# Transformer block: distance-based causal attention and a binary-weight feed-forward network

A Trainium2 kernel in raw Bass, and a series of changes to it. Each change is traced through the code, then its result is given.

The kernel runs a transformer block over batches of 512 tokens by 256 features, so `NT` is 4 and `ND` is 2. Each engine has its own instruction stream: a preamble prepares the weights and the attention of the first batches, and `body(n, ...)` then overlaps the feed-forward layers of batch `n` with the attention of batch `n + 1`. The Tensor engine writes PSUM banks `fbank`, `mbank` and `coord_bank`, which the Scalar and Vector engines read, among other things to form the high and low parts of matmul operands. The Pool engine masks the probabilities, computes reciprocal roots and adds `v_bias` to the kept input, while the sync queue moves most of the data. All order between engines comes from counting semaphores, each raised by `then_inc` and awaited by `wait_ge`.

## The inputs

The reference program's inputs, by name, type and shape:

~~~text
L0_attn_x: float32 [8, 512, 256]
L0_attn_wq: float32 [256, 256]
L0_attn_bq: float32 [256]
L0_attn_wk: float32 [256, 256]
L0_attn_bk: float32 [256]
L0_attn_wv: float32 [256, 256]
L0_attn_bv: float32 [256]
L0_attn_wo: float32 [256, 256]
L0_attn_bo: float32 [256]
L0_attn_w3d: float32 [3, 256]
L0_attn_b3d: float32 [3]
L0_ffn_k0: bool [512, 1024]
L0_ffn_k1: bool [1024, 1024]
L0_ffn_k2: bool [1024, 256]
L0_ffn_s0: float32 []
L0_ffn_s1: float32 []
L0_ffn_s2: float32 []
~~~

## The kernel

This version passes the check below. Parts that the changes do not touch are left out, as marked.

~~~python
from contextlib import ExitStack
import concourse.bass as bass
from concourse import mybir
ALU = mybir.AluOpType
ACT = mybir.ActivationFunctionType
F32 = mybir.dt.float32
F16 = mybir.dt.float16
BF16 = mybir.dt.bfloat16
U8 = mybir.dt.uint8
I32 = mybir.dt.int32
AX_X = mybir.AxisListType.X
P = 128
HEADS = 16
EPS = 1e-5
TINY = 2.0 ** -100
XN_SCALE = 2.0 ** 10
W0_SCALE = 2.0 ** -4
W1_SCALE = 2.0 ** -10
OUT_SCALE = 2.0 ** 4 * 4.0
W_SCALE = 2.0 ** 14
V_SCALE = 2.0 ** 6
E_SCALE = 2.0 ** 15
FBANKS = 3
def block_kernel(nc, x, wv, bv, wo, bo, w3d, b3d, k0, k1, k2, s0, s1, s2, out):
    BATCHES, SEQ, D = x.shape
    FF = k1.shape[0]
    NT = SEQ // P
    ND = D // P
    NF = FF // P
    COORDS = w3d.shape[0]
    PARTS = 3
    SCORE_SCALE = 1.0 / (D // HEADS) ** 0.5
    USES = 2 * NF + NT // 2
    VC = D + COORDS
    ROW = [sum(SEQ - j * P for j in range(kt)) for kt in range(NT)]
    NS = ROW[-1] + SEQ - (NT - 1) * P
    NS_OPS = NT * COORDS
    EARLY = (3, 2)
    W1_ON_POOL = NF - 2
    KEY_ORDER = [*range(1, NT), 0]
    CHUNKS = [(SEQ, NS), (0, SEQ)]
    assert USES % FBANKS == 0 and FF == k0.shape[1] and k0.shape[0] == 2 * D
    with ExitStack() as ctx:
        def sb(name, shape, dt):
            return ctx.enter_context(nc.sbuf_tensor(name, shape, dt))
        def psum(name, shape, dt=F32):
            return ctx.enter_context(nc.psum_tensor(name, shape, dt))
        def sem(name):
            return ctx.enter_context(nc.semaphore(name))
# ... lines 50 to 207 left out
        def squares_before(i):
            return i * NS_OPS - len(EARLY)
        def tokens(dram, i):
            return dram[i].rearrange("(t p) d -> p t d", p=P)
        def spread(vector):
            return vector.rearrange("(a n) -> a n", a=1).to_broadcast([P, vector.shape[0]])
        @block.sync
        def _(sp):
            def load_x(i):
                if not (isinstance(i, int) and i == 0):
                    sp.wait_ge(xn1_done, i * NT)
                sp.dma_start(x_in[:, :, :], tokens(x, i)).then_inc(x_loaded, 16)
            def load_keep(i):
                if not (isinstance(i, int) and i == 0):
                    sp.wait_ge(biased, i * NT)
                sp.dma_start(x_keep[:, :, :], tokens(x, i)).then_inc(keep_loaded, 16)
            def move_x1(i):
                sp.dma_start(x1_cur[:, :, :], x1_new[:, :, :]).then_inc(x1_moved, 16)
            def store_y(n):
                for half in range(2):
                    sp.wait_ge(bank_free, n * USES + 2 * NF + half + 1 + FBANKS)
                    t = 2 * half
                    sp.dma_start(tokens(out, n)[:, t:t + 2, :], y[:, t:t + 2, :]).then_inc(y_stored, 16)
# ... lines 231 to 233 left out
            for j, s in enumerate((s0, s1, s2)):
                sp.dma_start(scales[:, j:j + 1], spread(s)).then_inc(scales_loaded, 16)
            sp.dma_start(bo_wide[:, :], spread(bo)).then_inc(rows_loaded, 16)
            sp.dma_start(k1_bits[:, :, :], k1.rearrange("(c p) f -> p c f", p=P)).then_inc(k1_loaded, 16)
            sp.dma_start(k0_bits[:, :, :], k0.rearrange("(c p) f -> p c f", p=P)).then_inc(k0_loaded, 16)
# ... lines 239 to 245 left out
            def body(n, keep, ahead):
                if ahead:
                    load_x(n + 3)
                if keep:
                    load_keep(n + 2)
                store_y(n)
                sp.wait_ge(y_stored, n * 32 + 32)
                sp.wait_ge(x1_done, n * NT + 2 * NT)
                move_x1(n + 1)
# ... lines 255 to 261 left out
        def _(pool):
            def rstd1_of(i):
                pool.wait_ge(ve1_done, i * 1 + 1)
                nc.gpsimd.tensor_tensor(rstd1[:, :], ve1[:, :], neg_half[:, :], ALU.pow).then_inc(rstd1_done, 1)
            def rstd2_of(i):
                pool.wait_ge(ve2_done, i * 1 + 1)
                nc.gpsimd.tensor_tensor(rstd2[:, :], ve2[:, :], neg_half[:, :], ALU.pow).then_inc(rstd2_done, 1)
            def mask(i):
                for kt in KEY_ORDER:
                    pool.wait_ge(exp_done, i * 2 + (2 if kt == 0 else 1))
                    diagonal = probs[:, ROW[kt]:ROW[kt] + P]
                    nc.gpsimd.tensor_tensor(diagonal, diagonal, causal[:, :], ALU.mult).then_inc(masked, 1)
            def bias_x(i):
                pool.wait_ge(keep_loaded, i * 16 + 16)
                if not (isinstance(i, int) and i == 0):
                    pool.wait_ge(x1_done, i * NT)
                for t in range(NT):
                    nc.gpsimd.tensor_tensor(x_biased[:, t, :], x_keep[:, t, :], v_bias[:, :], ALU.add)\
                        .then_inc(biased, 1)
# ... lines 281 to 300 left out
            for c in range(W1_ON_POOL):
                nc.gpsimd.tensor_scalar(w1[:, c, :], k1_bits[:, c, :], w_factors[:, 1:2], w_factors[:, 2:3],
                                        ALU.mult, ALU.add).then_inc(w1_made, 1)
            pool.wait_ge(k0_loaded, 16)
            for c in range(ND):
                for half, to in enumerate((w0, w0_minus)):
                    nc.gpsimd.tensor_scalar(to[:, c, :], k0_bits[:, half * ND + c, :], w_factors[:, 0:1], 0.0,
                                            ALU.mult, ALU.add).then_inc(w0_scaled, 1)
                pool.wait_ge(w0_scaled, 2 * c + 2)
                nc.gpsimd.tensor_tensor(w0[:, c, :], w0[:, c, :], w0_minus[:, c, :], ALU.subtract)\
                    .then_inc(w0_made, 1)
            rstd1_of(1)
            mask(0)
            pool.wait_ge(v_bias_made, 1)
            bias_x(0)
            pool.wait_ge(k2_loaded, 16)
            for c in range(0, NF, NF // 2):
                nc.gpsimd.tensor_scalar(w2[:, c:c + NF // 2, :], k2_bits[:, c:c + NF // 2, :], 2.0, -1.0,
                                        ALU.mult, ALU.add).then_inc(w2_made, 1)
            rstd2_of(0)
            def body(n, ahead):
                if ahead:
                    rstd1_of(n + 2)
                mask(n + 1)
                bias_x(n + 1)
                rstd2_of(n + 1)
# ... lines 327 to 330 left out
        def _(act):
            def xn1_hi(i, banks=mbank):
                for c in range(ND):
                    act.wait_ge(xn1_turned, i * ND + c + 1)
                    if c == 0 and not (isinstance(i, int) and i == 0):
                        act.wait_ge(v_summed, i * NT)
                    nc.scalar.activation(xn1_t[:, 0, c, :], banks[c][:, :], ACT.Copy).then_inc(xn1_t_hi_done, 1)
            def v_hi(i, t, banks=2 * mbank):
                act.wait_ge(v_summed, i * NT + t + 1)
                if t == 0 and not (isinstance(i, int) and i == 0):
                    act.wait_ge(attn_summed, i * NT)
                nc.scalar.activation(v[:, 0, t, 0:D], banks[t][:, 0:D], ACT.Copy,
                                     scale=V_SCALE / (XN_SCALE * W_SCALE)).then_inc(v_hi_done, 1)
            def pos_t_out(i):
                act.wait_ge(pos_turned, i * 1 + 1)
                if not (isinstance(i, int) and i == 0):
                    act.wait_ge(coords_spread, i * 1)
                pt = mbank[0][0:PARTS * COORDS, 0:SEQ // 2].bitcast(BF16)
                nc.scalar.activation(pos_t[:, :], pt, ACT.Copy).then_inc(pos_t_done, 1)
            def squares(i, kt, coords=range(COORDS)):
                if kt == NT - 1 and 0 in coords:
                    act.wait_ge(coords_spread, i * 1 + 1)
                    act.wait_ge(pos_neg_done, i * 1 + 1)
                    if not (isinstance(i, int) and i == 0):
                        act.wait_ge(sum_xyz_done, i * 2)
                n = SEQ - kt * P
                for c in coords:
                    nc.scalar.activation(square[:, c, ROW[kt]:ROW[kt] + n], coord_bank[c][:, kt * P:SEQ],
                                         ACT.Square, bias=pos_neg[:, kt, c:c + 1]).then_inc(squares_done, 1)
            def distance(i, h):
                act.wait_ge(sum_xyz_done, i * 2 + h + 1)
                a, b = CHUNKS[h]
                nc.scalar.activation(dist[:, a:b], sum_xyz[:, a:b], ACT.Sqrt).then_inc(dist_done, 1)
            def exponent(i, h):
                act.wait_ge(dist_done, i * 2 + h + 1)
                if h == 0 and not (isinstance(i, int) and i == 0):
                    act.wait_ge(probs_done, i * NT)
                a, b = CHUNKS[h]
                nc.scalar.activation(probs[:, a:b], dist[:, a:b], ACT.Exp, scale=-SCORE_SCALE).then_inc(exp_done, 1)
            def probs_high(i):
                for j, kt in enumerate(KEY_ORDER):
                    act.wait_ge(masked, i * NT + j + 1)
                    if j == 0 and not (isinstance(i, int) and i == 0):
                        act.wait_ge(attn_summed, i * NT)
                    row = slice(ROW[kt], ROW[kt] + SEQ - kt * P)
                    nc.scalar.activation(probs_hi[:, row], probs[:, row], ACT.Copy, scale=E_SCALE)\
                        .then_inc(probs_hi_done, 1)
            def h_hi(i):
                for c in range(ND):
                    act.wait_ge(xn2_turned, i * ND + c + 1)
                    nc.scalar.activation(h_t[:, 0, c, :], mbank[c][:, :], ACT.Copy).then_inc(h_hi_done, 1)
            def relu_hi(n, use):
                act.wait_ge(bank_summed, n * USES + use + 1)
                r = r0 if use < NF else r1
                nc.scalar.activation(r[:, 0, use % NF, :], fbank[use % FBANKS][:, :], ACT.Relu)\
                    .then_inc(relu_hi_done, 1)
            act.dma_start(small_rows[0:COORDS * ND, :], w3d.rearrange("c (a p) -> (c a) p", p=P))\
                .then_inc(small_loaded, 16)
            act.dma_start(small_rows[COORDS * ND:, :], bv.rearrange("(a p) -> a p", p=P)).then_inc(small_loaded, 16)
            act.dma_start(b3d_wide[:, :], spread(b3d)).then_inc(rows_loaded, 16)
            for c in range(ND):
                act.wait_ge(wo_turned, c + 1)
                nc.scalar.activation(wo_t[:, c, :], mbank[c][:, 0:D], ACT.Copy).then_inc(wo_t_made, 1)
            xn1_hi(0)
            pos_t_out(0)
            for kt in EARLY:
                squares(0, kt, range(COORDS - 1))
            for c in range(ND):
                act.wait_ge(powers_known, 2)
                nc.scalar.activation(wvo[:, 0, c, 0:D], fbank[1 + c][:, 0:D], ACT.Copy, scale=factors[:, 0, 0:1])\
                    .then_inc(weights_hi_made, 1)
            squares(0, 1, range(COORDS - 1))
            act.wait_ge(early_diff_done, len(EARLY))
            squares(0, 1, range(COORDS - 1, COORDS))
            squares(0, 0)
            distance(0, 0)
            v_hi(0, 0)
            distance(0, 1)
            v_hi(0, 1)
            exponent(0, 0)
            v_hi(0, 2)
            exponent(0, 1)
            v_hi(0, 3)
            probs_high(0)
            xn1_hi(1, early_turn_banks)
            act.wait_ge(k1_loaded, 16)
            act.wait_ge(factors_made, 3)
            for c in range(W1_ON_POOL, NF):
                nc.scalar.activation(w1[:, c, :], k1_bits[:, c, :], ACT.Identity, bias=w_factors[:, 2:3],
                                     scale=w_factors[:, 1:2]).then_inc(w1_made, 1)
            for t in range(NT):
                v_hi(1, t, early_v_banks)
            h_hi(0)
            def body(n, attention, ahead):
                relu_hi(n, 0)
                relu_hi(n, 1)
                if attention:
                    pos_t_out(n + 1)
                relu_hi(n, 2)
                relu_hi(n, 3)
                relu_hi(n, 4)
                for m, c in ((5, 0), (6, 1), (7, 2)):
                    if attention:
                        squares(n + 1, NT - 1, [c])
# ... lines 435 to 465 left out
        def _(dve):
            def moments(i, stats, stats_done, mean, ve, part, part_done, scale, ve_done):
                dve.wait_ge(stats_done, i * NT + NT)
                nc.vector.tensor_tensor(part[:, 0, :], stats[:, :, 1], stats[:, :, 4], ALU.add).then_inc(part_done, 1)
                nc.vector.tensor_tensor(part[:, 1, :], stats[:, :, 1], stats[:, :, 4], ALU.subtract)\
                    .then_inc(part_done, 1)
                nc.vector.scalar_tensor_tensor(out=part[:, 2, :], in0=stats[:, :, 2], scalar=D * EPS,
                                               in1=stats[:, :, 5], op0=ALU.add, op1=ALU.add).then_inc(part_done, 1)
                dve.wait_ge(part_done, i * 5 + 2)
                nc.vector.scalar_tensor_tensor(out=part[:, 3, :], in0=part[:, 1, :], scalar=0.25 * scale,
# ... lines 476 to 478 left out
                nc.vector.scalar_tensor_tensor(out=ve[:, :], in0=part[:, 2, :], scalar=scale / D,
                                               in1=part[:, 3, :], op0=ALU.mult, op1=ALU.add).then_inc(ve_done, 1)
            def ln1(i):
                dve.wait_ge(x_loaded, i * 16 + 16)
                for t in range(NT):
                    nc.vector.bn_stats(stats1[:, t, :], x_in[:, t, :]).then_inc(stats1_done, 1)
                moments(i, stats1, stats1_done, mean1, ve1, part1, part1_done, XN_SCALE ** -2, ve1_done)
            def normalize1(i):
                dve.wait_ge(rstd1_done, i * 1 + 1)
                dve.wait_ge(part1_done, i * 5 + 5)
                if not (isinstance(i, int) and i == 0):
                    dve.wait_ge(xn1_turned, i * ND)
                for t in range(NT):
                    nc.vector.tensor_scalar(xn1[:, t, :], x_in[:, t, :], mean1[:, t:t + 1], rstd1[:, t:t + 1],
                                            ALU.subtract, ALU.mult).then_inc(xn1_done, 1)
            def xn1_lo(i, banks=mbank):
                for c in range(ND):
                    dve.wait_ge(xn1_t_hi_done, i * ND + c + 1)
                    nc.vector.tensor_tensor(xn1_t[:, 1, c, :], banks[c][:, :], xn1_t[:, 0, c, :], ALU.subtract)\
                        .then_inc(xn1_t_done, 1)
            def v_lo(i, t, banks=2 * mbank):
                dve.wait_ge(v_hi_done, i * NT + t + 1)
                nc.vector.scalar_tensor_tensor(out=v[:, 1, t, 0:D], in0=banks[t][:, 0:D],
                                               scalar=V_SCALE / (XN_SCALE * W_SCALE), in1=v[:, 0, t, 0:D],
                                               op0=ALU.mult, op1=ALU.subtract).then_inc(v_done, 1)
            def positions(i, t, sums, spread_bias, tiles):
                if t == 0 and not (isinstance(i, int) and i == 0):
                    dve.wait_ge(squares_done, squares_before(i))
                nc.vector.scalar_tensor_tensor(out=pos[:, t:t + tiles, :], in0=sums, scalar=factors[:, 1, 1:2],
                                               in1=spread_bias, op0=ALU.mult, op1=ALU.add).then_inc(pos_done, tiles)
            def positions_of(i, t, banks=2 * mbank):
                dve.wait_ge(v_summed, i * NT + t + 1)
                positions(i, t, banks[t][:, D:VC], b3d_wide[:, :], 1)
            def split_pos(i):
                dve.wait_ge(pos_done, i * NT + NT)
                nc.vector.tensor_scalar(pos_neg[:, :, :], pos[:, :, :], -1.0, None, ALU.mult).then_inc(pos_neg_done, 1)
                nc.vector.tensor_copy(pos_parts[:, :, 0, :], pos[:, :, :]).then_inc(split_done, 1)
# ... lines 516 to 525 left out
            def early_squares(kt):
                if kt == EARLY[0]:
                    dve.wait_ge(coords_spread, 1)
                row = slice(ROW[kt], ROW[kt] + SEQ - kt * P)
                c = COORDS - 1
                nc.vector.tensor_scalar(early_diff[:, row], coord_bank[c][:, kt * P:SEQ], pos_neg[:, kt, c:c + 1],
                                        None, ALU.add).then_inc(early_diff_done, 1)
                dve.wait_ge(early_diff_done, EARLY.index(kt) + 1)
                nc.vector.tensor_tensor(square[:, c, row], early_diff[:, row], early_diff[:, row], ALU.mult)\
                    .then_inc(early_squares_done, 1)
            def sums(i, h):
                a, b = CHUNKS[h]
                if isinstance(i, int) and i == 0:
                    dve.wait_ge(early_squares_done, len(EARLY))
                dve.wait_ge(squares_done, squares_before(i + 1) - (COORDS if h == 0 else 0))
                nc.vector.scalar_tensor_tensor(out=sum_xy[:, a:b], in0=square[:, 0, a:b], scalar=TINY,
                                               in1=square[:, 1, a:b], op0=ALU.max, op1=ALU.add)\
                    .then_inc(sum_xy_done, 1)
                dve.wait_ge(sum_xy_done, i * 2 + h + 1)
                nc.vector.tensor_tensor(sum_xyz[:, a:b], sum_xy[:, a:b], square[:, 2, a:b], ALU.add)\
                    .then_inc(sum_xyz_done, 1)
            def probs_low(i):
                for j, kt in enumerate(KEY_ORDER):
                    dve.wait_ge(probs_hi_done, i * NT + j + 1)
                    row = slice(ROW[kt], ROW[kt] + SEQ - kt * P)
                    nc.vector.scalar_tensor_tensor(out=probs_lo[:, row], in0=probs[:, row], scalar=E_SCALE,
                                                   in1=probs_hi[:, row], op0=ALU.mult, op1=ALU.subtract)\
                        .then_inc(probs_done, 1)
            def residual(i, t):
                dve.wait_ge(attn_summed, i * NT + t + 1)
                nc.vector.reciprocal(rsum[:, 0, t:t + 1], mbank[t % 2][:, D:D + 1]).then_inc(rsum_done, 1)
                dve.wait_ge(rsum_done, i * 2 * NT + 2 * t + 1)
                nc.vector.tensor_scalar(rsum[:, 1, t:t + 1], rsum[:, 0, t:t + 1], factors[:, 0, 1:2], None, ALU.mult)\
# ... lines 559 to 563 left out
                nc.vector.scalar_tensor_tensor(out=x1_new[:, t, :], in0=mbank[t % 2][:, 0:D],
                                               scalar=rsum[:, 1, t:t + 1], in1=x_biased[:, t, :],
                                               op0=ALU.mult, op1=ALU.add).then_inc(x1_done, 1)
            def ln2_stats(i, t):
                dve.wait_ge(x1_done, i * NT + t + 1)
                nc.vector.bn_stats(stats2[:, t, :], x1_new[:, t, :]).then_inc(stats2_done, 1)
            def ln2_var(i):
                moments(i, stats2, stats2_done, mean2, ve2, part2, part2_done, XN_SCALE ** -2, ve2_done)
            def normalize2(i):
                dve.wait_ge(rstd2_done, i * 1 + 1)
                dve.wait_ge(part2_done, i * 5 + 5)
                if not (isinstance(i, int) and i == 0):
                    dve.wait_ge(xn2_turned, i * ND)
                for t in range(NT):
                    nc.vector.tensor_scalar(xn2[:, t, :], x1_new[:, t, :], mean2[:, t:t + 1], rstd2[:, t:t + 1],
                                            ALU.subtract, ALU.mult).then_inc(xn2_done, 1)
            def h_lo(i):
                for c in range(ND):
                    dve.wait_ge(h_hi_done, i * ND + c + 1)
                    nc.vector.tensor_tensor(h_t[:, 1, c, :], mbank[c][:, :], h_t[:, 0, c, :], ALU.subtract)\
                        .then_inc(h_done, 1)
            def relu_lo(n, use):
                r = r0 if use < NF else r1
                dve.wait_ge(relu_hi_done, n * 2 * NF + use + 1)
                nc.vector.scalar_tensor_tensor(out=r[:, 1, use % NF, :], in0=fbank[use % FBANKS][:, :], scalar=0.0,
                                               in1=r[:, 0, use % NF, :], op0=ALU.max, op1=ALU.subtract)\
                    .then_inc(bank_free, 1)
            def finish(n, half):
                use = 2 * NF + half
                dve.wait_ge(bank_summed, n * USES + use + 1)
                if half == 0:
                    dve.wait_ge(x1_moved, n * 16 + 16)
                t = 2 * half
                z = fbank[use % FBANKS][:, :].rearrange("p (t d) -> p t d", d=D)
                nc.vector.scalar_tensor_tensor(out=y[:, t:t + 2, :], in0=z, scalar=out_factor[:, 1:2],
                                               in1=x1_cur[:, t:t + 2, :], op0=ALU.mult, op1=ALU.add)\
                    .then_inc(bank_free, 1)
            def powers_of(j):
                dve.wait_ge(largest_turned, 2 - j)
                row = largest_row[:, j:j + 1]
                up, down = powers[:, j, 0:1], powers[:, j, 1:2]
                at = (1 - j) * 5
                nc.vector.reduce_max(row, fbank[0][0:1, 0:P], AX_X).then_inc(power_steps, 1)
                dve.wait_ge(power_steps, at + 1)
                nc.vector.tensor_scalar(row, row, TINY, None, ALU.max).then_inc(power_steps, 1)
                dve.wait_ge(power_steps, at + 2)
                nc.vector.tensor_scalar(down.bitcast(I32), row.bitcast(I32), 0xFF << 23, None, ALU.bitwise_and)\
                    .then_inc(power_steps, 1)
                dve.wait_ge(power_steps, at + 3)
                nc.vector.tensor_scalar(up.bitcast(I32), down.bitcast(I32), -1.0, float(254 << 23),
                                        ALU.mult, ALU.add).then_inc(power_steps, 1)
                dve.wait_ge(power_steps, at + 4)
                nc.vector.tensor_scalar(up, up, W_SCALE, None, ALU.mult)
                nc.vector.tensor_scalar(down, down, 1.0 / V_SCALE if j == 0 else 1.0 / (XN_SCALE * W_SCALE), None,
                                        ALU.mult).then_inc(power_steps, 1)
                dve.wait_ge(powers_spread, 2 - j)
                nc.vector.tensor_copy(factors[:, j, :], fbank[0][:, P:P + 2]).then_inc(powers_known, 1)
            nc.vector.memset(ones_row[:, :], 1.0).then_inc(ones_made, 1)
            nc.vector.memset(v[:, 1, :, D:D + 1], 0.0).then_inc(ones_made, 1)
            nc.vector.memset(v[:, 0, :, D:D + 1], 1.0).then_inc(bank_free, FBANKS)
            ln1(0)
            dve.wait_ge(small_turned, 1)
            nc.vector.tensor_copy(small_cols[:, :], fbank[0][:, 0:ND * (COORDS + 1)]).then_inc(small_made, 1)
            dve.wait_ge(small_made, 1)
            nc.vector.tensor_reduce(largest[:, 1:2], small_cols[:, 0:ND * COORDS], AX_X, ALU.max,
# ... lines 629 to 634 left out
            powers_of(1)
            dve.wait_ge(powers_known, 1)
            w3d_in = small_cols[:, 0:ND * COORDS].rearrange("p (c a) -> p a c", a=ND)
            nc.vector.tensor_scalar(wvo[:, 0, :, D:VC], w3d_in, factors[:, 1, 0:1], None, ALU.mult)\
                .then_inc(w3d_made, 1)
            dve.wait_ge(w3d_made, 1)
            nc.vector.scalar_tensor_tensor(out=wvo[:, 1, :, D:VC], in0=w3d_in, scalar=factors[:, 1, 0:1],
                                           in1=wvo[:, 0, :, D:VC], op0=ALU.mult, op1=ALU.subtract)\
                .then_inc(w3d_made, 1)
            dve.wait_ge(scales_loaded, 48)
            nc.vector.tensor_scalar(signs[:, :], scales[:, 0:2], 0.0, 2.0, ALU.is_ge, ALU.mult).then_inc(signs_made, 1)
            dve.wait_ge(signs_made, 1)
            nc.vector.tensor_scalar(signs[:, :], signs[:, :], -1.0, None, ALU.add).then_inc(signs_made, 1)
            dve.wait_ge(signs_made, 2)
            nc.vector.tensor_tensor(magnitudes[:, :], scales[:, 0:2], signs[:, :], ALU.mult).then_inc(signs_made, 1)
            nc.vector.tensor_scalar(w_factors[:, 0:1], signs[:, 0:1], 2.0 * W0_SCALE, None, ALU.mult)\
                .then_inc(factors_made, 1)
            nc.vector.tensor_scalar(w_factors[:, 1:2], signs[:, 1:2], 2.0 * W1_SCALE, None, ALU.mult)\
                .then_inc(factors_made, 1)
            nc.vector.tensor_scalar(w_factors[:, 2:3], signs[:, 1:2], -W1_SCALE, None, ALU.mult)\
                .then_inc(factors_made, 1)
            xn1_lo(0)
            dve.wait_ge(rows_loaded, 32)
            dve.wait_ge(pos_summed, 1)
            positions(0, 0, fbank[0][:, 2 * P:2 * P + NT * COORDS].rearrange("p (t c) -> p t c", c=COORDS),
                      b3d_wide[:, :].rearrange("p (a c) -> p a c", a=1).to_broadcast([P, NT, COORDS]), NT)
            split_pos(0)
            for c in range(ND):
                dve.wait_ge(wvo_summed, c + 1)
                nc.vector.tensor_reduce(largest_of_tile[:, c:c + 1], fbank[1 + c][:, 0:D], AX_X, ALU.max,
                                        apply_absolute_value=True).then_inc(abs_done, 1)
            dve.wait_ge(abs_done, ND)
            nc.vector.reduce_max(largest[:, 0:1], largest_of_tile[:, :], AX_X).then_inc(largest_found, 1)
            powers_of(0)
            dve.wait_ge(wvo_summed, ND + 1)
            nc.vector.tensor_tensor(v_bias[:, :], mbank[1][:, 0:D], bo_wide[:, :], ALU.add)\
                .then_inc(v_bias_made, 1)
            for kt in EARLY:
                early_squares(kt)
            sums(0, 0)
            for c in range(ND):
                dve.wait_ge(weights_hi_made, c + 1)
                nc.vector.scalar_tensor_tensor(out=wvo[:, 1, c, 0:D], in0=fbank[1 + c][:, 0:D],
                                               scalar=factors[:, 0, 0:1], in1=wvo[:, 0, c, 0:D],
                                               op0=ALU.mult, op1=ALU.subtract).then_inc(wvo_made, 1)
            sums(0, 1)
            dve.wait_ge(signs_made, 3)
            nc.vector.scalar_tensor_tensor(out=out_factor[:, 0:1], in0=magnitudes[:, 0:1], scalar=OUT_SCALE,
                                           in1=magnitudes[:, 1:2], op0=ALU.mult, op1=ALU.mult)\
                .then_inc(out_factor_made, 1)
            dve.wait_ge(out_factor_made, 1)
            nc.vector.tensor_tensor(out_factor[:, 1:2], out_factor[:, 0:1], scales[:, 2:3], ALU.mult)\
                .then_inc(out_factor_made, 1)
            dve.wait_ge(out_factor_made, 2)
            ln1(1)
            v_lo(0, 0)
            v_lo(0, 1)
            normalize1(1)
            v_lo(0, 2)
            v_lo(0, 3)
            probs_low(0)
            for t in range(NT):
                residual(0, t)
                ln2_stats(0, t)
                if t == 1:
                    xn1_lo(1, early_turn_banks)
            ln2_var(0)
            for t in range(2):
                v_lo(1, t, early_v_banks)
                positions_of(1, t, early_v_banks)
            normalize2(0)
            for t in range(2, NT):
                v_lo(1, t, early_v_banks)
                positions_of(1, t, early_v_banks)
            h_lo(0)
            split_pos(1)
            def body(n, attention, ahead):
# ... lines 712 to 758 left out
        def _(pe):
            def turn_xn1(i, banks=mbank):
                pe.wait_ge(xn1_done, i * NT + NT)
                for c in range(ND):
                    for t in range(NT):
                        last = nc.tensor.transpose(banks[c][:, t * P:(t + 1) * P], xn1[:, t, c * P:(c + 1) * P],
                                                   ident[:, :])
                    last.then_inc(xn1_turned, 1)
            PASSES = ((0, 0), (0, 1), (1, 0))
            def values(i, t, columns=VC, banks=2 * mbank):
                if t == 0:
                    pe.wait_ge(xn1_t_done, i * ND + ND)
                if banks[t] in banks[:t]:
                    pe.wait_ge(v_done, i * NT + t - 1)
                    if columns > D:
                        pe.wait_ge(pos_done, i * NT + t - 1)
                for c in range(ND):
                    for a, b in PASSES:
                        last = nc.tensor.matmul(banks[t][:, 0:columns], xn1_t[:, a, c, t * P:(t + 1) * P],
                                                wvo[:, b, c, 0:columns], start=(c == 0 and (a, b) == (0, 0)),
                                                stop=(c == ND - 1 and (a, b) == PASSES[-1]))
                last.then_inc(v_summed, 1)
            def turn_pos(i):
                pe.wait_ge(split_done, i * 5 + 5)
                pt = mbank[0][0:PARTS * COORDS, 0:SEQ // 2].bitcast(BF16)
                for t in range(NT):
                    last = nc.tensor.transpose(pt[:, t * P:(t + 1) * P],
                                               pos_parts[:, t].rearrange("p a c -> p (a c)"), identb[:, :])
                last.then_inc(pos_turned, 1)
            def spread_coords(i):
                pe.wait_ge(pos_t_done, i * 1 + 1)
                if not (isinstance(i, int) and i == 0):
                    pe.wait_ge(squares_done, squares_before(i))
                for c in range(COORDS):
                    last = nc.tensor.matmul(coord_bank[c][:, :], pick[:, c, :], pos_t[:, :], start=True, stop=True)
                last.then_inc(coords_spread, 1)
            def attend(i, qt):
                if qt == 0:
                    pe.wait_ge(probs_done, i * NT + NT)
                    pe.wait_ge(v_done, i * NT + NT)
                if qt >= 2:
                    pe.wait_ge(x1_done, i * NT + qt - 1)
                for kt in range(qt + 1):
                    col = ROW[kt] + (qt - kt) * P
                    for a, b in PASSES:
                        e = (probs_hi, probs_lo)[a]
                        last = nc.tensor.matmul(mbank[qt % 2][:, 0:D + 1], e[:, col:col + P], v[:, b, kt, :],
                                                start=(kt == 0 and (a, b) == (0, 0)),
                                                stop=(kt == qt and (a, b) == PASSES[-1]))
                last.then_inc(attn_summed, 1)
            def turn_xn2(i):
                for c in range(ND):
                    for t in range(NT):
                        if c == 0:
                            pe.wait_ge(xn2_done, i * NT + t + 1)
                        last = nc.tensor.transpose(mbank[c][:, t * P:(t + 1) * P], xn2[:, t, c * P:(c + 1) * P],
                                                   ident[:, :])
                    last.then_inc(xn2_turned, 1)
            def hidden(n, use, weights, source, k_tiles):
                m = use % NF
                if m or weights is w0:
                    pe.wait_ge(bank_free, n * USES + use + 1)
                for k in range(k_tiles):
                    if weights is w0 and m == 0:
                        pe.wait_ge(h_done, n * ND + k + 1)
                    if weights is w1 and m == 0:
                        pe.wait_ge(bank_free, n * USES + max(k, use - FBANKS) + 1 + FBANKS)
                    for part in range(2):
                        last = nc.tensor.matmul(fbank[use % FBANKS][:, :], weights[:, k, m * P:(m + 1) * P],
                                                source[:, part, k, :], start=(k == 0 and part == 0),
                                                stop=(k == k_tiles - 1 and part == 1))
                last.then_inc(bank_summed, 1)
            def layer0(n, m):
                hidden(n, m, w0, h_t, ND)
            def layer1(n, m):
                hidden(n, NF + m, w1, r0, NF)
            def layer2(n, half, tiles=(0, 1)):
                use = 2 * NF + half
                if half == 1 and 0 in tiles:
                    pe.wait_ge(bank_free, n * USES + use + 1)
                for s in tiles:
                    t = 2 * half + s
                    for k in range(NF):
                        if half == 0 and s == 0:
                            pe.wait_ge(bank_free, n * USES + NF + max(k, NF - FBANKS) + 1 + FBANKS)
# ... lines 844 to 847 left out
                if 1 in tiles:
                    last.then_inc(bank_summed, 1)
            def turn_largest(j):
                pe.wait_ge(largest_found, 2 - j)
                nc.tensor.transpose(fbank[0][0:1, 0:P], largest[:, j:j + 1], ident[:, :]).then_inc(largest_turned, 1)
            def spread_powers(j):
                pe.wait_ge(power_steps, (2 - j) * 5)
                nc.tensor.matmul(fbank[0][:, P:P + 2], ones_row[:, :], powers[:, j, :], start=True, stop=True)\
                    .then_inc(powers_spread, 1)
            def wvo_tile(c):
                for j in range(ND):
                    last = nc.tensor.matmul(fbank[1 + c][:, 0:D], wv_rows[:, j, c * P:(c + 1) * P], wo_t[:, j, :],
                                            start=(j == 0), stop=(j == ND - 1))
                last.then_inc(wvo_summed, 1)
            pe.wait_ge(ident_made, 1)
            pe.wait_ge(small_loaded, 32)
            nc.tensor.transpose(fbank[0][:, 0:ND * (COORDS + 1)], small_rows[:, :],
                                ident[0:ND * (COORDS + 1), 0:ND * (COORDS + 1)]).then_inc(small_turned, 1)
            pe.wait_ge(wo_loaded, 16)
            for c in range(ND):
                for o in range(ND):
                    last = nc.tensor.transpose(mbank[c][:, o * P:(o + 1) * P], wo_rows[:, o, c * P:(c + 1) * P],
                                               ident[:, :])
                last.then_inc(wo_turned, 1)
            turn_largest(1)
            pe.wait_ge(wo_t_made, ND)
            pe.wait_ge(wv_loaded, 16)
            wvo_tile(0)
            turn_xn1(0)
            pe.wait_ge(ones_made, 2)
            spread_powers(1)
            pe.wait_ge(w3d_made, 2)
            pe.wait_ge(xn1_t_done, ND)
            for t in range(NT):
                at = 2 * P + t * COORDS
                for c in range(ND):
                    for a, b in PASSES:
                        last = nc.tensor.matmul(fbank[0][:, at:at + COORDS], xn1_t[:, a, c, t * P:(t + 1) * P],
                                                wvo[:, b, c, D:VC], start=(c == 0 and (a, b) == (0, 0)),
                                                stop=(c == ND - 1 and (a, b) == PASSES[-1]))
            last.then_inc(pos_summed, 1)
            wvo_tile(1)
            pe.wait_ge(ident_made, 2)
            turn_pos(0)
            turn_largest(0)
            pe.wait_ge(consts_made, 1 + PARTS)
            spread_coords(0)
            spread_powers(0)
            pe.wait_ge(bv_spread, ND)
            for j in range(ND):
                last = nc.tensor.matmul(mbank[1][:, 0:D], bv_wide[:, j, :], wo_t[:, j, :],
                                        start=(j == 0), stop=(j == ND - 1))
            last.then_inc(wvo_summed, 1)
            pe.wait_ge(wvo_made, ND)
            pe.wait_ge(pos_t_done, 1)
            pe.wait_ge(v_bias_made, 1)
            for t in range(NT):
                values(0, t, D)
            turn_xn1(1, early_turn_banks)
            for qt in range(NT):
                attend(0, qt)
            pe.wait_ge(squares_done, squares_before(1))
            pe.wait_ge(early_squares_done, len(EARLY))
            for t in range(NT):
                values(1, t, banks=early_v_banks)
            pe.wait_ge(x1_done, NT)
            turn_xn2(0)
            pe.wait_ge(v_done, 2 * NT)
            pe.wait_ge(pos_done, 2 * NT)
            pe.wait_ge(w0_made, ND)
            pe.wait_ge(w1_made, NF)
            pe.wait_ge(w2_made, 2)
            def body(n, attention, ahead):
                layer0(n, 0)
                layer0(n, 1)
                if attention:
                    turn_pos(n + 1)
                layer0(n, 2)
                layer0(n, 3)
                if attention:
                    spread_coords(n + 1)
                for m in range(4, NF):
                    layer0(n, m)
                for m in range(0, 5):
                    layer1(n, m)
                if attention:
                    attend(n + 1, 0)
                    attend(n + 1, 1)
                layer1(n, 5)
                if attention:
                    attend(n + 1, 2)
                    attend(n + 1, 3)
# ... lines 940 to 962 left out
INPUTS = ["L0_attn_x", "L0_attn_wv", "L0_attn_bv", "L0_attn_wo", "L0_attn_bo", "L0_attn_w3d", "L0_attn_b3d",
          "L0_ffn_k0", "L0_ffn_k1", "L0_ffn_k2", "L0_ffn_s0", "L0_ffn_s1", "L0_ffn_s2"]
def kernel(**inputs):
# ... lines 966 to 970 left out
    for name in INPUTS:
# ... lines 972 to 975 left out
        args.append(nc.dram_tensor(name + "_dram", a.shape, mybir.dt.from_np(a.dtype), kind="ExternalInput").ap())
    shape = inputs["L0_attn_x"].shape
    args.append(nc.dram_tensor("out_dram", shape, F32, kind="ExternalOutput").ap())
# ... lines 979 to 982 left out
~~~

## The check

Each version is built for the chip and then run in the instruction-level simulator with its race detector on. The run must end, and the outputs must be finite and agree with the reference within bounds. A version can fail by a data race (a PSUM bank conflict among them), a semaphore race, a deadlock, NaN or inf, wrong values, a read of memory that it has not written, or a refusal by the build. The simulator fills memory that was never written with NaN and refuses most reads of bytes that still belong to an earlier tile.

## Change 1, to the kernel above

~~~diff
--- before.py
+++ after.py
@@ -900,7 +900,6 @@
             last.then_inc(wvo_summed, 1)
             pe.wait_ge(wvo_made, ND)
             pe.wait_ge(pos_t_done, 1)
-            pe.wait_ge(v_bias_made, 1)
             for t in range(NT):
                 values(0, t, D)
             turn_xn1(1, early_turn_banks)
~~~

The change removes the Tensor engine's wait on `v_bias_made` that stood before the `values(0, t, D)` loop. Two things are to be checked: whether the wait for `wvo_made` at `ND` places the `v_bias` add's read of `mbank[1]` before the first write of `values` into that bank, and whether every later Tensor-engine write to `mbank[1]` is ordered after that read without the removed wait.

The add reads `mbank[1][:, 0:D]` on the Vector engine, in front of the `early_squares` loop. Behind it come four instructions of `early_squares`, two of `sums(0, 0)`, and then the loop over `range(ND)` whose two instructions raise `wvo_made` to 2. The Trainium skill, "PSUM — Partial Sum Buffer", states that the Vector queue is strict FIFO, and `dve.wait_ge(early_squares_done, len(EARLY))` holds that queue until instructions behind the add have completed. So `pe.wait_ge(wvo_made, ND)` opens only after the read. `values(0, 0, D)` then writes `mbank[0]`, and `values(0, 1, D)` is the first to write `mbank[1]`.

After the bias matmuls the Tensor engine's next line is that same wait, so no write to `mbank[1]` stands between. `values(0, 3, D)`, `attend(0, 1)`, `attend(0, 3)` and `turn_xn2(0)` use `mbank[1]` later in the same queue, all behind the wait. The add's own input is covered by `dve.wait_ge(wvo_summed, ND + 1)`, a count of 3. For `mbank[1]`, `wvo_made` gives every order that the removed line gave.

Verdict: it passes the check.

Result: the version passed the check.

## Change 2, to the kernel above

~~~diff
--- before.py
+++ after.py
@@ -399,9 +399,7 @@
                 act.wait_ge(powers_known, 2)
                 nc.scalar.activation(wvo[:, 0, c, 0:D], fbank[1 + c][:, 0:D], ACT.Copy, scale=factors[:, 0, 0:1])\
                     .then_inc(weights_hi_made, 1)
-            squares(0, 1, range(COORDS - 1))
-            act.wait_ge(early_diff_done, len(EARLY))
-            squares(0, 1, range(COORDS - 1, COORDS))
+            squares(0, 1)
             squares(0, 0)
             distance(0, 0)
             v_hi(0, 0)
~~~

The change merges the two partial `squares(0, 1)` calls into one and drops the Scalar engine's wait on `early_diff_done` between them. Two things are to be checked: whether the reads of `coord_bank[COORDS - 1]` by `squares(0, 1)` and by `early_squares` need no order between them, and whether the columns of `square` that the two functions write are disjoint.

With `c` at 2, `squares(0, 1)` has the Scalar engine read columns 128 to 511 of `coord_bank[2]`, and `squares(0, 0)` reads all 512. On the Vector engine `early_squares(3)` and `early_squares(2)` read columns 384 to 511 and 256 to 511 of that bank, again on 128 partitions. The Scalar engine's last wait in front of its reads is `act.wait_ge(powers_known, 2)`, raised by `powers_of(0)`, which precedes `early_squares`. The Vector engine's wait is `dve.wait_ge(coords_spread, 1)`, which counts the Tensor engine's spread and no square. Neither engine waits for the other's read. The Trainium skill, "PSUM — Partial Sum Buffer", states that two engines on one bank and quadrant collide, reads against reads included, and that the hardware does not arbitrate. The order was needed.

In `square[:, 2, ...]`, `squares(0, 1)` writes columns 512 to 895, while `early_squares` writes 1152 to 1279 and 896 to 1151. Those writes are disjoint, so the fault lies in the reads of the bank alone.

Verdict: it fails with a data race.

Result: the version failed with a data race.

~~~text
PsumBankConflict: PSUM bank conflict (core 0): DVE READ(coord_bank2) and the earlier Activation READ(coord_bank2) both use PSUM bank 5, partitions 0-31, and nothing orders them: the earlier instruction is Activation instruction #20 and engine DVE is only synchronized with Activation instructions through #8. Two engines may not access one 2048-byte PSUM bank within the same 32-partition quadrant at the same time, reads included and whether or not their bytes overlap (here partitions 0-127 on Activation and 0-127 on DVE): the bank is one single-ported RAM per partition and the hardware does not arbitrate. On trn2 the NEFF runs to completion and NRT reports TRAINIUM_NC_ERROR_TYPE_PSUM_COLLISION (NRT_EXEC_COMPLETED_WITH_ERR, code 1004), a colliding read can return corrupted data and a colliding Activation or DVE write is mostly dropped; measured for every pairing of a PE write, an Activation read or write and a DVE read or write in one block, clean across quadrants and across banks. Order the two with a semaphore wait, or put them on different banks. (neuron-cc's scheduler fences such pairs, in a pass concourse does not run; Tile serializes the accesses to each PSUM bank.)
[cut]
~~~

## Change 3, to the kernel above

~~~diff
--- before.py
+++ after.py
@@ -666,9 +666,6 @@
             dve.wait_ge(abs_done, ND)
             nc.vector.reduce_max(largest[:, 0:1], largest_of_tile[:, :], AX_X).then_inc(largest_found, 1)
             powers_of(0)
-            dve.wait_ge(wvo_summed, ND + 1)
-            nc.vector.tensor_tensor(v_bias[:, :], mbank[1][:, 0:D], bo_wide[:, :], ALU.add)\
-                .then_inc(v_bias_made, 1)
             for kt in EARLY:
                 early_squares(kt)
             sums(0, 0)
@@ -678,6 +675,9 @@
                                                scalar=factors[:, 0, 0:1], in1=wvo[:, 0, c, 0:D],
                                                op0=ALU.mult, op1=ALU.subtract).then_inc(wvo_made, 1)
             sums(0, 1)
+            dve.wait_ge(wvo_summed, ND + 1)
+            nc.vector.tensor_tensor(v_bias[:, :], fbank[0][:, D:2 * D], bo_wide[:, :], ALU.add)\
+                .then_inc(v_bias_made, 1)
             dve.wait_ge(signs_made, 3)
             nc.vector.scalar_tensor_tensor(out=out_factor[:, 0:1], in0=magnitudes[:, 0:1], scalar=OUT_SCALE,
                                            in1=magnitudes[:, 1:2], op0=ALU.mult, op1=ALU.mult)\
@@ -894,18 +894,19 @@
             spread_coords(0)
             spread_powers(0)
             pe.wait_ge(bv_spread, ND)
+            pe.wait_ge(pos_done, NT)
             for j in range(ND):
-                last = nc.tensor.matmul(mbank[1][:, 0:D], bv_wide[:, j, :], wo_t[:, j, :],
+                last = nc.tensor.matmul(fbank[0][:, D:2 * D], bv_wide[:, j, :], wo_t[:, j, :],
                                         start=(j == 0), stop=(j == ND - 1))
             last.then_inc(wvo_summed, 1)
             pe.wait_ge(wvo_made, ND)
             pe.wait_ge(pos_t_done, 1)
-            pe.wait_ge(v_bias_made, 1)
             for t in range(NT):
                 values(0, t, D)
             turn_xn1(1, early_turn_banks)
             for qt in range(NT):
                 attend(0, qt)
+            pe.wait_ge(v_bias_made, 1)
             pe.wait_ge(squares_done, squares_before(1))
             pe.wait_ge(early_squares_done, len(EARLY))
             for t in range(NT):
~~~

The change moves the bias product from `mbank[1]` to `fbank[0][:, D:2 * D]`, moves the `v_bias` add behind `sums(0, 1)`, and rearranges the Tensor engine's waits. Two things are to be checked: whether the bias matmuls are ordered against the read of `fbank[0][:, P:P + 2]` in `powers_of(0)`, and whether nothing overwrites `fbank[0][:, D:2 * D]` before the add reads it.

`spread_powers(0)` writes `fbank[0][:, P:P + 2]` and raises `powers_spread` to 2. On that count `powers_of(0)` reads the two columns with `nc.vector.tensor_copy(factors[:, j, :], fbank[0][:, P:P + 2])`, whose only increment goes to `powers_known`. The Tensor engine meanwhile reaches `pe.wait_ge(bv_spread, ND)` and `pe.wait_ge(pos_done, NT)`. `pos_done` got its 4 from `positions(0, ...)`, ahead of `powers_of(0)` on the Vector queue, so it is already met. No wait there counts the copy. The bias matmuls may write columns 256 to 511 while the copy reads 128 and 129. The Trainium skill, "PSUM — Partial Sum Buffer", states that a write and a read of one bank and quadrant collide even at disjoint columns, and that the read mostly returns wrong data. This is a race.

The product itself is kept for the add. `values(0, t, D)` writes `mbank`, and `turn_xn1(1, early_turn_banks)` waits for `xn1_done` at 8, which needs `normalize1(1)`, queued behind the add. The copy in `powers_of(0)` decides.

Verdict: it fails with a data race.

Result: the version failed with a data race.

~~~text
PsumBankConflict: PSUM bank conflict (core 0): DVE READ(fbank0) and the earlier PE WRITE(fbank0) both use PSUM bank 0, partitions 0-31, and nothing orders them: the earlier instruction is PE instruction #54 and engine DVE is only synchronized with PE instructions through #52. Two engines may not access one 2048-byte PSUM bank within the same 32-partition quadrant at the same time, reads included and whether or not their bytes overlap (here partitions 0-127 on PE and 0-127 on DVE): the bank is one single-ported RAM per partition and the hardware does not arbitrate. On trn2 the NEFF runs to completion and NRT reports TRAINIUM_NC_ERROR_TYPE_PSUM_COLLISION (NRT_EXEC_COMPLETED_WITH_ERR, code 1004), a colliding read can return corrupted data and a colliding Activation or DVE write is mostly dropped; measured for every pairing of a PE write, an Activation read or write and a DVE read or write in one block, clean across quadrants and across banks. Order the two with a semaphore wait, or put them on different banks. (neuron-cc's scheduler fences such pairs, in a pass concourse does not run; Tile serializes the accesses to each PSUM bank.)
[cut]
~~~
